# A change to a kernel

A Trainium2 kernel in raw Bass. Each change is traced through the code before it is run; then its result is given, and at the end why.

## The inputs

From the reference program:

~~~python
kernel_name = 'mk_lm_tower_d2_tok_ids1024_r4_046d5b'
~~~

The reference program's inputs, by name, type and shape:

~~~text
x: int32 [4, 512]
L0_tok_tok_emb: float32 [50257, 256]
L0_tok_pos_emb: float32 [5000, 256]
L0_tok_W_in: float32 [4, 1024, 256]
L0_tok_conv_w: float32 [4, 512, 1, 4]
L0_tok_conv_b: float32 [4, 512]
L0_tok_W_B: float32 [4, 64, 512]
L0_tok_W_C: float32 [4, 512, 64]
L0_tok_D_vec: float32 [4, 512]
L0_tok_W_out: float32 [4, 256, 512]
L0_tok_ln_g: float32 [4, 256]
L0_tok_ln_b: float32 [4, 256]
L0_attn_in_proj_w: float32 [256, 1024]
L0_attn_conv_w: float32 [512, 1, 4]
L0_attn_conv_b: float32 [512]
L0_attn_x_proj_w: float32 [512, 33]
L0_attn_dt_w: float32 [512]
L0_attn_dt_b: float32 [512]
L0_attn_A_log: float32 [512, 16]
L0_attn_D: float32 [512]
L0_attn_out_proj_w: float32 [512, 256]
L0_ffn_slot_query: float32 [1, 16, 256]
L0_ffn_d_Wq: float32 [256, 256]
L0_ffn_d_Wk: float32 [256, 256]
L0_ffn_d_Wv: float32 [256, 256]
L0_ffn_d_Wo: float32 [256, 256]
L0_ffn_d_bq: float32 [256]
L0_ffn_d_bk: float32 [256]
L0_ffn_d_bv: float32 [256]
L0_ffn_d_bo: float32 [256]
L0_ffn_c_Wq: float32 [256, 256]
L0_ffn_c_Wk: float32 [256, 256]
L0_ffn_c_Wv: float32 [256, 256]
L0_ffn_c_Wo: float32 [256, 256]
L0_ffn_c_bq: float32 [256]
L0_ffn_c_bk: float32 [256]
L0_ffn_c_bv: float32 [256]
L0_ffn_c_bo: float32 [256]
L0_ffn_e_ln_g: float32 [16, 256]
L0_ffn_e_ln_b: float32 [16, 256]
L0_ffn_e_W1: float32 [16, 256, 1024]
L0_ffn_e_b1: float32 [16, 1024]
L0_ffn_e_Wg: float32 [16, 256, 1024]
L0_ffn_e_bg: float32 [16, 1024]
L0_ffn_e_W2: float32 [16, 1024, 256]
L0_ffn_e_b2: float32 [16, 256]
L1_attn_in_proj_w: float32 [1024, 256]
L1_attn_conv_w: float32 [512, 64, 4]
L1_attn_conv_b: float32 [512]
L1_attn_ln_g: float32 [512]
L1_attn_ln_b: float32 [512]
L1_attn_fc_w: float32 [256, 512]
L1_attn_fc_b: float32 [256]
L1_attn_cproj_w: float32 [512, 256]
L1_attn_cproj_b: float32 [512]
L1_attn_out_w: float32 [256, 512]
L1_ffn_Wg: float32 [8, 256]
L1_ffn_W1: float32 [8, 704, 256]
L1_ffn_W2: float32 [8, 256, 704]
L1_ffn_W3: float32 [8, 704, 256]
~~~

## The kernel

This version passes the check below. Parts that the changes do not touch are left out, as marked.

~~~python
from contextlib import ExitStack
import numpy as np
import concourse.bass as bass
from concourse import mybir
ALU = mybir.AluOpType
ACT = mybir.ActivationFunctionType
F32 = mybir.dt.float32
I32 = mybir.dt.int32
U32 = mybir.dt.uint32
F32R = mybir.dt.float32r
AX = mybir.AxisListType
P = 128
D = 256
KD = D // P
B = 4
T = 512
TT = T // P
INNER = 512
MI = INNER // P
# ... lines 20 to 26 left out
        mm = pe.matmul(out, a, b, start=(start and i == 0), stop=(stop and i == len(terms) - 1))
    return mm
def token_stage(nc, K, a):
    L, N, DECAY, INP = 4, 64, 0.95, 0.05
    with ExitStack() as ctx:
        sem = lambda n: K["sem"](n)
        sb = lambda n, s, d=F32: ctx.enter_context(nc.sbuf_tensor(n, s, d))
        h, ident, bank = K["h"], K["ident"], K["bank"]
        w_in, w_in_high, w_in_low = sb("w_in", [P, KD, 2 * INNER]), sb("w_in_high", [P, KD, 2 * INNER], F32R), sb("w_in_low", [P, KD, 2 * INNER], F32R)
        w_b = sb("w_b", [P, MI, N])
        w_c, w_c5, w_c_high, w_c_low = sb("w_c", [N, INNER]), sb("w_c5", [N, INNER]), sb("w_c_high", [N, INNER], F32R), sb("w_c_low", [N, INNER], F32R)
        w_out = sb("w_out", [P, MI, D])
        par, taps, d_vec = sb("par", [P, L, 6 * MI]), sb("taps", [P, 5 * MI]), sb("d_vec", [P, MI])
        ln_g, ln_b = sb("ln_g", [P, D]), sb("ln_b", [P, D])
        decay = sb("decay", [N, T])
        xT, u, sg, hs, yg = sb("xT", [P, 2, 2, KD, T], F32R), sb("u", [P, 2, MI, T]), sb("sg", [P, 2, MI, T]), sb("hs", [N, T]), sb("yg", [P, 2, MI, T])
# ... lines 43 to 45 left out
        acc, yt = sb("acc", [P, 2, T]), sb("yt", [P, 2, T])
# ... lines 47 to 58 left out
        p_psum, p_tap, p_conv1, p_conv2, p_conv, u_ready = sem("p_psum"), sem("p_tap"), sem("p_conv1"), sem("p_conv2"), sem("p_conv"), sem("u_ready")
        g_psum, g_ready = sem("g_psum"), sem("g_ready")
        bu_psum, hs_ready = sem("bu_psum"), sem("hs_ready")
        y_psum, yt_ready, yg_ready = sem("y_psum"), sem("yt_ready"), sem("yg_ready")
        o_psum, z_ready, stats, var, veps, rstd_ready, xg_ready, x_ready = (
            sem("o_psum"), sem("z_ready"), sem("stats"), sem("var"), sem("veps"), sem("rstd_ready"), sem("xg_ready"), sem("x_ready"))
# ... lines 65 to 77 left out
        def _(sp):
# ... lines 79 to 144 left out
        def _(pe):
# ... lines 146 to 150 left out
            def step(l, s, n, new, mid, old, last):
# ... lines 152 to 172 left out
                if old:
# ... lines 174 to 180 left out
                    for j in range(2):
# ... lines 182 to 185 left out
                        mm.then_inc(o_psum, 1)
# ... lines 187 to 206 left out
        def _(act):
            def step(l, s, n, new, mid, old, last):
                def state_high():
                    at(act, hs_made, n)
                    at(act, y_psum, (n - 2) * MI)
                    act.activation(hs_parts[:, (s + 1) % 2, 0, :], hs[:, :], ACT.Copy).then_inc(hs_high, 1)
# ... lines 213 to 216 left out
                def split_w_in():
                    act.wait_ge(w_in_loaded, l * 16 + 16)
                    at(act, g_psum, n * MI)
                    act.activation(w_in_high[:, :, :], w_in[:, :, :], ACT.Copy).then_inc(w_in_split, 1)
# ... lines 221 to 224 left out
                for k in range(KD):
                    act.activation(xT[:, s % 2, 0, k, :], bank[PT[k]][:, :], ACT.Copy).then_inc(xT_high, 1)
                if not isinstance(l, int) and s == 0:
                    split_w_in()
                if s == 1:
                    act.wait_ge(w_c_loaded, l * 16 + 16)
                    at(act, y_psum, n * MI - MI)
                    act.activation(w_c5[:, :], w_c[:, :], ACT.Copy, scale=INP).then_inc(w_c_scaled, 1)
                    at(act, w_c_scaled, l + 1)
                    act.activation(w_c_high[:, :], w_c5[:, :], ACT.Copy).then_inc(w_c_split, 1)
                def silu_u(m):
# ... lines 236 to 238 left out
                    act.activation(u[:, s % 2, m, :], acc[:, m % 2, :], ACT.Silu).then_inc(u_ready, 1)
# ... lines 240 to 244 left out
                act.activation(high[:, s % 2, :], split[:, s % 2, :], ACT.Copy).then_inc(e_high, 1)
# ... lines 246 to 261 left out
        def _(dve):
# ... lines 263 to 270 left out
            def split_w_in(l):
                at(dve, w_in_split, l * 2 + 1)
                dve.tensor_tensor(w_in_low[:, :, :], w_in[:, :, :], w_in_high[:, :, :], ALU.subtract).then_inc(w_in_split, 1)
# ... lines 274 to 280 left out
            def step(l, s, n, new, mid, old, last):
# ... lines 282 to 339 left out
                if new:
                    if s == 0:
                        at(dve, taps_set, l + 1)
                    for m in range(MI):
                        pb = bank[PP[m % 2]]
                        for j, before, done in ((1, p_tap, p_conv1), (2, p_conv1, p_conv2), (3, p_conv2, p_conv)):
                            at(dve, before, n * MI + m + 1)
                            dve.scalar_tensor_tensor(acc[:, m % 2, j:T], pb[:, 0:T - j], taps[:, 4 * m + 3 - j:4 * m + 4 - j],
                                                     acc[:, m % 2, j:T], ALU.mult, ALU.add).then_inc(done, 1)
# ... lines 349 to 357 left out
        def _(pool):
            ident, ones = K["ident"], K["ones"]
            pool.memset(ident[:, :], 0.0).then_inc(filled, 1)
# ... lines 361 to 377 left out
            def gate(n, s, ms):
                for m in ms:
                    at(pool, yt_ready, n * MI + m + 1)
                    at(pool, g_ready, n * MI + m + 1)
                    pool.tensor_tensor(yg[:, s % 2, m, :], yt[:, m % 2, :], sg[:, s % 2, m, :], ALU.mult).then_inc(yg_ready, 1)
# ... lines 383 to 397 left out
class Norm:
    def __init__(self, ctx, nc, K, name, banks):
        sem = lambda n: K["sem"](f"{name}_{n}")
        sb = lambda n, s: ctx.enter_context(nc.sbuf_tensor(f"{name}_{n}", s, F32))
        self.h, self.ident, self.K = K["h"], K["ident"], K
# ... lines 403 to 405 left out
        self.xn, self.xT = sb("xn", [P, TT, D]), sb("xT", [P, KD, T])
# ... lines 407 to 409 left out
    def dve_stats(self, dve, b, hb=None):
        hb = b if hb is None else hb
# ... lines 412 to 427 left out
    def dve_apply(self, dve, b, hb=None):
        hb = b if hb is None else hb
# ... lines 430 to 449 left out
def need(eng, sem, done):
    if done > 0:
        eng.wait_ge(sem, done)
def scan_stage(nc, K, a):
    S, LIM, SURE = 16, 10000.0, 9000.0
    G = B * S
    AHEAD = 6
    with ExitStack() as ctx:
        sem = lambda n: K["sem"]("s2_" + n)
        sb = lambda n, s, d=F32: ctx.enter_context(nc.sbuf_tensor("s2_" + n, s, d))
        h, ident, bank = K["h"], K["ident"], K["bank"]
        DB, HB, X6, X7 = 3, 3, 6, 7
        nm = Norm(ctx, nc, K, "s2n", (bank[X6], bank[X7]))
        w_in, w_x, w_dt, w_out = sb("w_in", [P, KD, 2 * INNER]), sb("w_x", [P, MI, 33]), sb("w_dt", [P, MI, P]), sb("w_out", [P, MI, D])
        par = sb("par", [P, 16 + 4 * MI])
        a_log, neg_a = sb("a_log", [P, MI, S]), sb("neg_a", [P, MI, S])
        acc, xc, sz = sb("acc", [P, MI, T]), sb("xc", [P, 2, MI, T]), sb("sz", [P, 2, MI, T])
        pre, soft = sb("pre", [P, MI, T]), sb("soft", [P, MI, T])
        dt, bc = sb("dt", [P, 2, MI, T]), sb("bc", [P, 2, TT, 2 * S])
        dtxT, w = sb("dtxT", [P, 2, TT, INNER]), sb("w", [P, 2, TT, INNER])
        dA, part = sb("dA", [P, AHEAD, T]), sb("part", [P, 2, INNER])
        hs, y = sb("hs", [P, 2, MI, T]), sb("y", [P, 2, TT, INNER])
        dtx, y2 = soft, pre
        yg = sb("yg", [P, MI, T])
        a_inv, xmax, dtmax, reach, absmax, allmax, bound, clips = sb("a_inv", [P, MI]), sb("xmax", [P, MI]), sb("dtmax", [P, MI]), sb("reach", [P, MI]), sb("absmax", [P, 2]), sb("allmax", [1, 2]), sb("bound", [1, 1]), sb("clips", [1, 1], I32)
        step_sum = sb("step_sum", [P, MI])
        absmax_psum = sem("absmax_psum")
        bnd, absmax_ready, allmax_ready, clips_ready = sem("bnd"), sem("absmax_ready"), sem("allmax_ready"), sem("clips_ready")
        loaded, neg_a_ready, w_dt_ready = sem("loaded"), sem("neg_a_ready"), sem("w_dt_ready")
        p_psum, p_tap, p_conv1, p_conv2, p_conv, xc_ready = sem("p_psum"), sem("p_tap"), sem("p_conv1"), sem("p_conv2"), sem("p_conv"), sem("xc_ready")
        z_psum, z_taken, sz_ready = sem("z_psum"), sem("z_taken"), sem("sz_ready")
        bc_psum, bc_ready, raw_psum = sem("bc_psum"), sem("bc_ready"), sem("raw_psum")
        pre_ready, abs_ready, exp_ready, ln_ready, dt_ready, dtx_ready = (
            sem("pre_ready"), sem("abs_ready"), sem("exp_ready"), sem("ln_ready"), sem("dt_ready"), sem("dtx_ready"))
        dtxT_psum, dtxT_ready = sem("dtxT_psum"), sem("dtxT_ready")
        w_pool, w_act, dA_ready, dBx_psum, hs_ready, hsT_psum, y_added = (
            sem("w_pool"), sem("w_act"), sem("dA_ready"), sem("dBx_psum"), sem("hs_ready"), sem("hsT_psum"), sem("y_added"))
        part_ready, part_added = sem("part_ready"), sem("part_added")
# ... lines 488 to 493 stand in the diff
            start(sp, *nm.sems)
            for to, src in ((w_in[:, :, :], a["s2_in"]), (w_x[:, :, :], a["s2_x"]), (w_out[:, :, :], a["s2_out"]),
                            (par[:, :], a["s2_par"]), (a_log[:, :, :], a["s2_alog"])):
# ... lines 497 to 529 stand in the diff
                mm.then_inc(bc_psum, 1)
# ... lines 531 to 536 stand in the diff
                    need(pe, dtxT_ready, n * TT + t - 1)
                for k in range(MI):
                    mm = pe.transpose(bank[(X6, X7)[t % 2]][:, k * P:(k + 1) * P], dtx[:, k, t * P:(t + 1) * P], ident[:, :])
                mm.then_inc(dtxT_psum, 1)
            def turn_bounds(n):
                need(pe, dtxT_ready, (n + 1) * TT)
                need(pe, absmax_ready, (n + 1) * 2)
                for i in range(2):
                    mm = pe.transpose(bank[X7][0:1, i * P:(i + 1) * P], absmax[:, i:i + 1], ident[:, :])
                mm.then_inc(absmax_psum, 1)
            def turn_input(g, c):
# ... lines 548 to 551 left out
                for t in range(TT):
                    mm = pe.transpose(input_bank(g, c)[:, t * P:(t + 1) * P], w[:, g % 2, t, c * P:(c + 1) * P], ident[:, :])
                mm.then_inc(dBx_psum, 1)
            def turn_state(g, t):
                need(pe, hs_ready, (g + 1) * MI)
                if t % 2 == 0:
                    need(pe, part_ready, 2 * g + t // 2 - 1)
                else:
                    need(pe, y_added, 2 * g + t // 2)
                for c in range(MI):
                    mm = pe.transpose(state_bank(g, t)[:, c * P:(c + 1) * P], hs[:, g % 2, c, t * P:(t + 1) * P], ident[:, :])
# ... lines 563 to 584 stand in the diff
            def beside(b, q):
                n, before = b + 1, b - 1
                if before >= 0 and 5 <= q < 9:
                    turn_y(before, q - 5)
                if before >= 0 and q in (16, 17):
# ... lines 590 to 598 left out
                if q in (14, 19, 24, 29):
                    project_z(n, (q - 14) // 5)
                if q == 36:
                    raw_dt(n, (0, 1))
                if q == 37:
                    raw_dt(n, (2, 3))
                if q == 38:
                    state_factors(n)
                if 50 <= q < 54:
# ... lines 608 to 624 stand in the diff
                for q in range(S * MI):
                    g, k = b * S + q // MI, q % MI
                    if k < MI - 1 and g:
                        turn_state(g - 1, k + 1)
                    if k == MI - 1:
                        turn_state(g, 0)
                    ahead = g * MI + k + DB
                    if ahead < G * MI:
                        turn_input(ahead // MI, ahead % MI)
# ... lines 634 to 641 stand in the diff
        def _(act):
# ... lines 643 to 659 stand in the diff
            def softplus_in(n, m):
# ... lines 661 to 666 stand in the diff
            def softplus_exp(n, m):
                need(act, abs_ready, n * MI + m + 1)
                act.activation(soft[:, m, :], soft[:, m, :], ACT.Exp, scale=-1.0).then_inc(exp_ready, 1)
            def softplus_ln(n, m):
                need(act, exp_ready, n * MI + m + 1)
                act.activation(soft[:, m, :], soft[:, m, :], ACT.Ln, bias=1.0).then_inc(ln_ready, 1)
            def take_dtx(n, t):
                need(act, dtxT_psum, n * TT + t + 1)
                act.activation(dtxT[:, n % 2, t, :], bank[(X6, X7)[t % 2]][:, :], ACT.Copy).then_inc(dtxT_ready, 1)
            def decay(g, c):
                b = g // S
                need(act, dt_ready, (b + 1) * MI)
                need(act, hs_ready, g * MI + c - AHEAD + 1)
                act.activation(dA[:, (g * MI + c) % AHEAD, :], dt[:, b % 2, c, :], ACT.Exp, scale=neg_a[:, c, g % S:g % S + 1]).then_inc(dA_ready, 1)
            def scale_state(g, t):
                b, s = g // S, g % S
                need(act, hsT_psum, g * TT + t + 1)
                if s == 0:
                    need(act, yT_psum, (b - 1) * MI)
                    to = y[:, b % 2, t, :]
                else:
                    need(act, part_added, (b * (S - 1) + s - 2) * 2 + t // 2 + 1 if s > 1 else b * (S - 1) * 2)
                    to = part[:, t // 2, :]
                act.activation(to, state_bank(g, t)[:, :], ACT.Copy, scale=bc[:, b % 2, t, S + s:S + s + 1]).then_inc(part_ready, 1)
            def weigh(g, t):
                b = g // S
# ... lines 693 to 695 left out
                act.activation(w[:, g % 2, t, :], dtxT[:, b % 2, t, :], ACT.Copy, scale=bc[:, b % 2, t, g % S:g % S + 1]).then_inc(w_act, 1)
            def beside(b, q):
                n = b + 1
                if n == B:
                    return
                if q == 11:
                    nm.act_copy(act, n)
                if q in (13, 18, 23, 28):
                    tap(n, (q - 13) // 5)
# ... lines 705 to 714 stand in the diff
                    softplus_exp(n, q - 38)
                if q == 42:
                    for m in range(MI):
                        softplus_ln(n, m)
                if 51 <= q < 55:
                    take_dtx(n, q - 51)
            nm.act_copy(act, 0)
            act.wait_ge(loaded, 80)
# ... lines 723 to 739 stand in the diff
                for t in (2, 3):
                    weigh(g, t)
                if g == 0:
                    for c in range(MI):
                        decay(0, c)
            for b in range(B):
                for q in range(S * MI):
                    g, k = b * S + q // MI, q % MI
                    if g + 1 < G:
                        decay(g + 1, k)
                    if k % 2 and g:
                        scale_state(g - 1, k)
# ... lines 752 to 765 stand in the diff
                dve.tensor_copy(bc[:, n % 2, :, :].rearrange("p t s -> p (t s)"), bank[X7][:, 0:TT * 2 * S]).then_inc(bc_ready, 1)
            def largest_x(n):
                need(dve, xc_ready, (n + 1) * MI)
                need(dve, bnd, n * 4)
                dve.tensor_reduce(xmax[:, :], xc[:, n % 2, :, :], AX.X, ALU.max, apply_absolute_value=True).then_inc(bnd, 1)
            def largest_factor(n):
# ... lines 772 to 783 stand in the diff
                dve.tensor_tensor(dtmax[:, :], reach[:, :], xmax[:, :], ALU.mult).then_inc(bnd, 1)
                need(dve, bnd, (n + 1) * 4)
                dve.tensor_reduce(absmax[:, 0:1], dtmax[:, :], AX.X, ALU.max).then_inc(absmax_ready, 1)
            def surely_small(n):
                need(dve, absmax_psum, n + 1)
                dve.tensor_reduce(allmax[:, :], bank[X7][0:1, 0:2 * P].rearrange("p (i c) -> p i c", i=2), AX.X, ALU.max).then_inc(allmax_ready, 1)
                need(dve, allmax_ready, n + 1)
                dve.tensor_tensor(bound[:, :], allmax[0:1, 0:1], allmax[0:1, 1:2], ALU.mult).then_inc(clips_ready, 1)
                need(dve, clips_ready, n * 2 + 1)
# ... lines 793 to 803 stand in the diff
                need(dve, hsT_psum, (g - 1) * TT)
                dve.tensor_tensor_scan(hs[:, g % 2, c, :], dA[:, (g * MI + c) % AHEAD, :], input_bank(g, c)[:, :], 0.0, ALU.mult, ALU.add).then_inc(hs_ready, 1)
            def clipped_scan(g, c):
                need(dve, dA_ready, g * MI + c + 1)
                need(dve, dBx_psum, g * MI + c + 1)
# ... lines 809 to 817 left out
            def add_y(g, t):
                b, s = g // S, g % S
                need(dve, hsT_psum, g * TT + t + 1)
                factor, state = bc[:, b % 2, t, S + s:S + s + 1], state_bank(g, t)[:, :]
                if s == 0:
# ... lines 823 to 829 stand in the diff
                if before >= 0 and 7 <= q < 11:
                    gate_y(before, q - 7)
                if before >= 0 and q in (18, 23):
                    residual(before, (q - 18) // 5)
                if n == B:
                    return
                if q == 0:
                    nm.dve_stats(dve, n)
                if q == 2:
                    nm.dve_apply(dve, n)
# ... lines 840 to 854 left out
            def all_states(b, clipped):
                for q in range(S * MI):
                    g, k = b * S + q // MI, q % MI
# ... lines 858 to 861 left out
            nm.dve_stats(dve, 0)
            nm.dve_apply(dve, 0)
            dve.wait_ge(loaded, 80)
            dve.tensor_scalar(a_log[:, :, :], a_log[:, :, :], -6.0, 6.0, ALU.max, ALU.min).then_inc(neg_a_ready, 1)
            for k in range(MI):
                dve.tensor_scalar(w_dt[:, k, :], K["ones"][:, :], w_x[:, k, 0:1], None, ALU.mult).then_inc(w_dt_ready, 1)
            dve.wait_ge(neg_a_ready, 2)
            dve.tensor_reduce(a_inv[:, :], neg_a[:, :, :], AX.X, ALU.min).then_inc(w_dt_ready, 1)
            dve.wait_ge(w_dt_ready, MI + 1)
            dve.reciprocal(a_inv[:, :], a_inv[:, :]).then_inc(w_dt_ready, 1)
            dve.wait_ge(w_dt_ready, MI + 2)
            dve.tensor_scalar(neg_a[:, :, :], neg_a[:, :, :], -1.0, None, ALU.mult).then_inc(neg_a_ready, 1)
# ... lines 874 to 884 stand in the diff
                dve.wait_ge(clips_ready, b * 2 + 2)
                dve.memset(nm.spare[:, :], 0.0)
                sure = dve.value_load(clips[0:1, 0:1], min_val=0, max_val=1)
                with dve.If(sure == 1):
# ... lines 889 to 898 stand in the diff
        @block.gpsimd
        def _(pool):
            def weigh(g, t):
                b = g // S
                need(pool, bc_ready, b + 1)
                need(pool, dtxT_ready, (b + 1) * TT)
                need(pool, dBx_psum, (g - 1) * MI)
                pool.tensor_tensor(w[:, g % 2, t, :], dtxT[:, b % 2, t, :], bc[:, b % 2, t, g % S:g % S + 1].broadcast_to([P, INNER]), ALU.mult).then_inc(w_pool, 1)
            def add_part(g, t):
                b, s = g // S, g % S
                if s == 0:
                    return
                need(pool, part_ready, 2 * g + t // 2 + 1)
                need(pool, part_added, (b * (S - 1) + s - 2) * 2 + t // 2 + 1 if s > 1 else 0)
                pool.tensor_tensor(y[:, b % 2, t, :], y[:, b % 2, t, :], part[:, t // 2, :], ALU.add).then_inc(part_added, 1)
            def weigh_x(n, m):
                need(pool, dt_ready, n * MI + m + 1)
                need(pool, xc_ready, n * MI + m + 1)
                pool.tensor_tensor(dtx[:, m, :], dt[:, n % 2, m, :], xc[:, n % 2, m, :], ALU.mult).then_inc(dtx_ready, 1)
            def gate(n, c):
# ... lines 919 to 921 left out
                pool.tensor_tensor(yg[:, c, :], y2[:, c, :], sz[:, n % 2, c, :], ALU.mult).then_inc(yg_ready, 1)
            def beside(b, q):
# ... lines 924 to 928 left out
                if q == 1:
                    nm.pool_rstd(pool, n)
                if 46 <= q < 50:
                    weigh_x(n, q - 46)
            nm.pool_rstd(pool, 0)
# ... lines 934 to 938 left out
            for b in range(B):
                for q in range(S * MI):
                    g, k = b * S + q // MI, q % MI
                    if k % 2 == 0 and g + 2 < G:
                        weigh(g + 2, k // 2)
                    beside(b, q)
                    if k == 2 and g:
                        add_part(g - 1, 1)
# ... lines 947 to 955 stand in the diff
    HS, R, KF = H * NS, B * NS, F // P
    G, GW = 4, 32
    NQ = NS // G
    with ExitStack() as ctx:
        sem = lambda n: K["sem"]("s3_" + n)
        sb = lambda n, s, d=F32: ctx.enter_context(nc.sbuf_tensor("s3_" + n, s, d))
        h, ident, bank = K["h"], K["ident"], K["bank"]
# ... lines 963 to 966 left out
        W1, Wg, W2 = sb("W1", [P, G, KD, F]), sb("Wg", [P, G, KD, F]), sb("W2", [P, G, KF, D])
        st, mv, ve, rstd, spare = sb("st", [P, B, TT, 6]), sb("mv", [P, B, TT, 2]), sb("ve", [P, B, TT]), sb("rstd", [P, B, TT]), sb("spare", [P, 1])
        xn, xT = sb("xn", [P, 3, TT, D]), sb("xT", [P, B, KD, T])
        qT = xT
# ... lines 971 to 978 left out
        pre, ug = xn[:, 0:2, :, :].rearrange("p c t d -> p (c t d)"), xn[:, 2:3, :, :].rearrange("p c t d -> p (c t d)")
# ... lines 980 to 1004 left out
        cpT_psum, cpT_ready, c_psum, hb_ready, h_ready = (sem(n) for n in ("cpT_psum", "cpT_ready", "c_psum", "hb_ready", "h_ready"))
# ... lines 1006 to 1010 left out
        def _(sp):
            for to, src in ((slotT[:, :, :], a["s3_slotT"]), (wts["dWq"][:, :, :], a["s3_dWq"]), (cols[:, :, :], a["s3_cols"]),
                            (mask[:, :, :], a["s3_mask"]), (wts["dWkT"][:, :, :], a["s3_dWkT"])):
                sp.dma_start(to, src).then_inc(first_loaded, 16)
            for n in ("dWv", "dWo", "cWq", "cWk", "cWv", "cWo"):
                sp.dma_start(wts[n][:, :, :], a["s3_" + n]).then_inc(loaded, 16)
            for to, src in ((e_b2[:, :, :], a["s3_b2"]), (rows[:, :, :], a["s3_rows"]), (c_bo[:, :], a["s3_cbo"].broadcast_to([P, D]))):
                sp.dma_start(to, src).then_inc(loaded, 16)
            sp.dma_start(e_bias[:, :], a["s3_bias"][:, :]).then_inc(bias_loaded, 16)
            for q in range(NQ):
                for w, name, done, used in ((W1, "s3_W1", W1_loaded, 4 * q - 2), (Wg, "s3_Wg", Wg_loaded, 4 * q)):
                    need(sp, u_psum, used)
                    for g in range(G):
                        sp.dma_start(w[:, g, :, :], a[name][q * G + g]).then_inc(done, 16)
                need(sp, y_psum, q)
                for g in range(G):
                    sp.dma_start(W2[:, g, :, :], a["s3_W2"][q * G + g]).then_inc(W2_loaded, 16)
        @block.tensor
        def _(pe):
            def keep_busy(n):
                for _ in range(n):
                    pe.matmul(bank[7][:, 0:P], ident[:, :], ident[:, :], start=True, stop=True)
# ... lines 1033 to 1123 left out
            for q in range(NQ):
                need(pe, q_ready, KD * min(q + 2, B))
                for j, (w, there) in enumerate(((W1, W1_loaded), (Wg, Wg_loaded))):
# ... lines 1127 to 1131 left out
                    pe.wait_ge(there, (q + 1) * (16 * G))
# ... lines 1133 to 1145 left out
                pe.wait_ge(W2_loaded, (q + 1) * (16 * G))
# ... lines 1147 to 1205 left out
        def _(act):
# ... lines 1207 to 1217 left out
            def copy_probs(b):
                for q in range(2):
                    act.wait_ge(prT_psum, 2 * b + q + 1)
                    need(act, g_psum, b)
                    act.activation(prT[:, 2 * q:2 * q + 2, :], bank[4 + q][:, :], ACT.Copy).then_inc(prT_ready, 1)
            def copy_mixed(b):
                act.wait_ge(g_psum, b + 1)
                need(act, v_psum, b)
                act.activation(gT[:, :, :], bank[6][:, :], ACT.Copy).then_inc(g_ready, 1)
            def copy_query(b):
                act.wait_ge(q_psum, b + 1)
                for m in range(KD):
                    act.activation(qT[:, b, m, :], bank[2 * min(b, 1) + m][:, :], ACT.Identity, bias=cols[:, m, 3:4]).then_inc(q_ready, 1)
# ... lines 1231 to 1242 left out
            for k in range(KD):
                act.activation(oT[:, k, :, :], bank[5][:, k * R:(k + 1) * R].rearrange("p (b s) -> p s b", b=B), ACT.Copy).then_inc(jact, 1)
            copy_query(1)
            act.wait_ge(jpe, 3)
            for k in range(KD):
                act.activation(hT[:, k, :, :], bank[6][:, k * R:(k + 1) * R].rearrange("p (b s) -> p s b", b=B), ACT.Copy).then_inc(jact, 1)
            for q in range(NQ):
                for c in range(4):
                    act.wait_ge(u_psum, q * 4 + c + 1)
                    need(act, ug_ready, q * 2)
                    act.activation(pre[:, c * 512:(c + 1) * 512], bank[c][:, :], ACT.Silu).then_inc(silu_ready, 1)
                for c in range(2):
                    act.wait_ge(ugT_psum, q * 2 + c + 1)
                    need(act, y_psum, q)
                    act.activation(ugT[:, 4 * c:4 * c + 4, :], bank[4 + c][:, :], ACT.Copy).then_inc(ugT_ready, 1)
# ... lines 1258 to 1263 left out
            def copy_slot_outputs(b):
                act.wait_ge(vw_psum, b + 1)
                need(act, c_psum, 2 * (b - 1))
                act.activation(vw[b % 2], bank[4][:, :].rearrange("p (g d) -> p g d", g=2), ACT.Copy).then_inc(vw_ready, 1)
            def copy_cross(b):
                for g in range(2):
                    act.wait_ge(cpT_psum, 2 * b + g + 1)
                    need(act, c_psum, 2 * (b - 1))
                    act.activation(cpT[b % 2][:, g, :], bank[4 + g][:, :], ACT.Copy).then_inc(cpT_ready, 1)
# ... lines 1273 to 1279 left out
        def _(dve):
# ... lines 1281 to 1422 left out
            def residual(b):
                dve.wait_ge(hb_ready, b + 1)
                for q in range(2):
                    dve.wait_ge(c_psum, 2 * b + q + 1)
                    hb = h[:, b, 2 * q:2 * q + 2, :].rearrange("p t d -> p (t d)")
# ... lines 1428 to 1443 left out
        def _(pool):
# ... lines 1445 to 1452 left out
            for b in range(B):
                pool.wait_ge(xn_ready, b + 1)
                hb = h[:, b, :, :]
# ... lines 1456 to 1460 left out
class Route:
    E, XW = 8, D + 2
# ... lines 1463 to 1465 left out
        self.h, self.ident, self.ones, self.eps, self.mhalf, self.X = K["h"], K["ident"], K["ones"], K["eps"], K["mhalf"], K["expert_rows"]
# ... lines 1467 to 1472 left out
        self.den, self.rden, self.hot, self.both = sb("den", [P, TT]), sb("rden", [P, TT]), sb("hot", [P, 2, TT, E]), sb("both", [P, TT, E])
        self.before, self.place, self.pick = sb("before", [P, TT + 1, E]), sb("place", [P, TT, E]), sb("pick", [P, 2, TT, E])
# ... lines 1475 to 1484 left out
        for to, src in ((self.wg[:, :, :], a["s5_wg"]), (self.tri[:, :], a["s5_tri"]), (self.iota_e[:, :], a["s5_iota_e"]),
                        (self.first_row[:, :, :], a["s5_first_row"]), (self.tok[:, :], a["s5_tok"])):
# ... lines 1487 to 1606 left out
def conv_stage(nc, K, a):
    TAPS, H1 = 4, T + 3
    with ExitStack() as ctx:
        sem = lambda n: K["sem"]("s4_" + n)
        sb = lambda n, s, d=F32: ctx.enter_context(nc.sbuf_tensor("s4_" + n, s, d))
        h, ident, bank = K["h"], K["ident"], K["bank"]
        nm = Norm(ctx, nc, K, "s4n", (bank[0], bank[1]))
        w_in, w_cv, w_fc, w_cp, w_out = (sb("w_in", [P, KD, 2 * INNER]), sb("w_cv", [P, MI, TAPS, P]), sb("w_fc", [P, MI, D]),
# ... lines 1615 to 1619 left out
        par = sb("par", [P, 4 * MI + KD])
# ... lines 1621 to 1628 left out
        X, pad = K["expert_rows"], sb("pad", [P, D + 2])
# ... lines 1630 to 1633 left out
        rnT_psum, rnT_ready, f_psum, f_ready, cp_psum, r2_ready, o_psum, h_ready = (
# ... lines 1635 to 1637 left out
        def _(sp):
# ... lines 1639 to 1660 left out
        def _(pe):
# ... lines 1662 to 1744 left out
        def _(act):
# ... lines 1746 to 1786 left out
        def _(dve):
# ... lines 1788 to 1820 left out
            for b in range(B):
# ... lines 1822 to 1867 left out
                for g in range(2):
                    at(dve, o_psum, b * 2 + g + 1)
                    hb = h[:, b, 2 * g:2 * g + 2, :].rearrange("p t d -> p (t d)")
                    dve.tensor_tensor(hb, bank[OUT[g]][:, :], hb, ALU.add).then_inc(h_ready, 1)
        @block.gpsimd
        def _(pool):
# ... lines 1874 to 1893 left out
def expert_stage(nc, K, a, out):
# ... lines 1895 to 1897 left out
    XR, YR = 5, 3
    XW = D + 2
    FC = [(i * P, min(P, F - i * P)) for i in range(-(-F // P))]
    with ExitStack() as ctx:
        sem = lambda n: K["sem"]("s5_" + n)
        sb = lambda n, s, d=F32: ctx.enter_context(nc.sbuf_tensor("s5_" + n, s, d))
        h, ident, bank = K["h"], K["ident"], K["bank"]
        X = K["expert_rows"]
# ... lines 1906 to 1913 left out
        xt, xT = sb("xt", [P, XR, XW]), sb("xT", [P, 3, 2, KD, P], F32R)
# ... lines 1915 to 1921 left out
        y_added = sem("y_added")
        block = ctx.enter_context(nc.Block())
        @block.sync
        def _(sp):
# ... lines 1926 to 1942 left out
        def _(pe):
            def keep_busy(n):
                for _ in range(n):
                    pe.matmul(bank[5][:, 0:P], ident[:, :], ident[:, :], start=True, stop=True)
# ... lines 1947 to 2002 left out
        def _(act):
# ... lines 2004 to 2010 left out
            def silu(i):
                act.wait_ge(h_psum, 3 * i + 2)
                need(act, hh_ready, i)
                act.activation(s1[:, 0:512], bank[0][:, :], ACT.Silu)
                act.activation(s1[:, 512:F], bank[1][:, 0:F - 512], ACT.Silu).then_inc(s1_ready, 1)
# ... lines 2016 to 2032 left out
        def _(dve):
# ... lines 2034 to 2100 left out
        def _(pool):
# ... lines 2102 to 2120 left out
def write_out(nc, K, out):
    with nc.semaphore("out_written") as out_written, nc.Block() as block:
        @block.sync
        def _(sp):
            sp.dma_start(out.rearrange("b (t p) d -> p b t d", p=P), K["h"][:, 0:B, :, :]).then_inc(out_written, 16)
            sp.wait_ge(out_written, 16)
def program(nc, a, out):
    with ExitStack() as ctx:
        sb = lambda n, s, d=F32: ctx.enter_context(nc.sbuf_tensor(n, s, d))
        K = {"h": sb("h", [P, B + 1, TT, D]), "ident": sb("ident", [P, P]), "ones": sb("ones", [P, P]), "mhalf": sb("mhalf", [P, 16]), "eps": sb("eps", [P, 16]),
             "bank": [ctx.enter_context(nc.psum_tensor(f"bank{i}", [P, 512], F32)) for i in range(8)]}
# ... lines 2132 to 2136 left out
        K["expert_rows"] = nc.dram_tensor("expert_rows", (8 * B * T + 8 * P, D + 2), F32, kind="Internal").ap()
        K["expert_parts"] = nc.dram_tensor("expert_parts", (4, B, 2, P, 2176), F32, kind="Internal").ap()
# ... lines 2139 to 2148 left out
def kernel(**inputs):
# ... lines 2150 to 2152 left out
    L = 4
# ... lines 2154 to 2218 left out
~~~

## The check

Each version is built for the chip and then run in the instruction-level simulator with its race detector on. The run must end, and the outputs must be finite and agree with the reference within bounds. A version can fail by a data race, a semaphore race, a deadlock, NaN or inf, wrong values, a read of memory that it has not written, or a refusal by the build. The simulator fills memory that was never written with NaN and refuses most reads of bytes that still belong to an earlier tile.

## Change 1, to the kernel above

~~~diff
--- before.py
+++ after.py
@@ -488,6 +488,10 @@
         yT_psum, y2_ready, yg_ready, o_psum, h_ready = sem("yT_psum"), sem("y2_ready"), sem("yg_ready"), sem("o_psum"), sem("h_ready")
         input_bank = lambda g, c: bank[(g * MI + c) % DB]
         state_bank = lambda g, t: bank[DB + (g * TT + t) % HB]
+        x_bank = lambda n, m: bank[X6 if n else m]
+        z_bank = lambda n, m: bank[X7 if n else (4, 5, 0, 1)[m]]
+        y_bank = lambda n, c: bank[(X6, X7)[c % 2] if n < B - 1 else (X6, X7, 0, 1)[c]]
+        o_bank = lambda n, i: bank[X7 if n < B - 1 else 4 + i]
         block = ctx.enter_context(nc.Block())
         @block.sync
         def _(sp):
@@ -497,33 +501,40 @@
                 sp.dma_start(to, src).then_inc(loaded, 16)
         @block.tensor
         def _(pe):
+            def keep_busy(n, to):
+                for _ in range(n):
+                    pe.matmul(bank[to][:, 0:P], ident[:, :], ident[:, :], start=True, stop=True)
             def turn_norm(n):
                 need(pe, y2_ready, (n - 1) * MI)
                 nm.pe_turn(pe, n)
             def project_x(n, m):
-                need(pe, p_conv, n * MI + m)
+                if n:
+                    need(pe, p_conv, n * MI + m)
                 if m == 0:
                     at(pe, nm.xT_ready, n + 1)
                 for k in range(KD):
-                    mm = pe.matmul(bank[X6][:, :], w_in[:, k, m * P:(m + 1) * P], nm.xT[:, k, :], start=(k == 0), stop=(k == KD - 1))
+                    mm = pe.matmul(x_bank(n, m)[:, :], w_in[:, k, m * P:(m + 1) * P], nm.xT[:, k, :], start=(k == 0), stop=(k == KD - 1))
                 mm.then_inc(p_psum, 1)
             def project_z(n, m):
-                need(pe, z_taken, n * MI + m)
+                if n:
+                    need(pe, z_taken, n * MI + m)
+                elif m >= 2:
+                    need(pe, p_conv, m - 1)
                 if m == 0:
                     at(pe, nm.xT_ready, n + 1)
                 elif n >= 2:
                     need(pe, h_ready, (n - 2) * 2 + min(m, 2))
                 for k in range(KD):
-                    mm = pe.matmul(bank[X7][:, :], w_in[:, k, INNER + m * P:INNER + (m + 1) * P], nm.xT[:, k, :], start=(k == 0), stop=(k == KD - 1))
+                    mm = pe.matmul(z_bank(n, m)[:, :], w_in[:, k, INNER + m * P:INNER + (m + 1) * P], nm.xT[:, k, :], start=(k == 0), stop=(k == KD - 1))
                 mm.then_inc(z_psum, 1)
             def raw_dt(n, ks):
-                need(pe, xc_ready, (n + 1) * MI)
+                need(pe, xc_ready, n * MI + ks[-1] + 1)
                 for k in ks:
                     mm = pe.matmul(bank[X6][:, :], w_dt[:, k, :], xc[:, n % 2, k, :], start=(k == 0), stop=(k == MI - 1))
                 if ks[-1] == MI - 1:
                     mm.then_inc(raw_psum, 1)
             def state_factors(n):
-                need(pe, sz_ready, (n + 1) * MI)
+                need(pe, sz_ready, (n + 1) * MI if n else 0)
                 for t in range(TT):
                     for k in range(MI):
                         mm = pe.matmul(bank[X7][:, t * 2 * S:(t + 1) * 2 * S], xc[:, n % 2, k, t * P:(t + 1) * P], w_x[:, k, 1:33], start=(k == 0), stop=(k == MI - 1))
@@ -531,6 +542,7 @@
             def turn_dtx(n, t):
                 if t < 2:
                     need(pe, dtx_ready, (n + 1) * MI)
+                    need(pe, pre_ready, (n + 1) * MI)
                     need(pe, abs_ready, (n + 1) * MI)
                     need(pe, bc_ready, n + 1)
                 else:
@@ -563,22 +575,22 @@
                 mm.then_inc(hsT_psum, 1)
             def turn_y(n, c):
                 if c == 0:
-                    need(pe, y_added, (n + 1) * (S * 2))
-                    need(pe, part_added, (n + 1) * (S - 1) * 2)
+                    need(pe, y_added, (n + 1) * (S * 2) + (2 if n == B - 1 else 0))
+                    need(pe, part_added, (n + 1) * (S - 1) * 2 - (2 if n == B - 1 else 0))
                     need(pe, allmax_ready, min(n + 2, B))
-                elif c >= 2:
+                elif c >= 2 and n < B - 1:
                     need(pe, y2_ready, n * MI + c - 1)
                 for t in range(TT):
-                    mm = pe.transpose(bank[(X6, X7)[c % 2]][:, t * P:(t + 1) * P], y[:, n % 2, t, c * P:(c + 1) * P], ident[:, :])
+                    mm = pe.transpose(y_bank(n, c)[:, t * P:(t + 1) * P], y[:, n % 2, t, c * P:(c + 1) * P], ident[:, :])
                 mm.then_inc(yT_psum, 1)
             def output(n, q, taken):
                 if q == 0:
                     need(pe, yg_ready, (n + 1) * MI)
-                if q % 2 == 0:
+                if q % 2 == 0 and n < B - 1:
                     need(pe, z_taken, taken)
                     need(pe, h_ready, n * 2 + q // 2)
                 for k in range(MI):
-                    mm = pe.matmul(bank[X7][:, (q % 2) * D:(q % 2 + 1) * D], yg[:, k, q * P:(q + 1) * P], w_out[:, k, :],
+                    mm = pe.matmul(o_bank(n, q // 2)[:, (q % 2) * D:(q % 2 + 1) * D], yg[:, k, q * P:(q + 1) * P], w_out[:, k, :],
                                    start=(k == 0), stop=(k == MI - 1))
                 if q % 2:
                     mm.then_inc(o_psum, 1)
@@ -608,17 +620,26 @@
                     turn_dtx(n, q - 50)
                 if q == 55:
                     turn_bounds(n)
+            keep_busy(14, 5)
             nm.pe_turn(pe, 0)
             pe.wait_ge(loaded, 80)
-            pe.wait_ge(w_dt_ready, MI)
             for m in range(MI):
                 project_x(0, m)
+            pe.wait_ge(w_dt_ready, MI)
+            raw_dt(0, (0,))
+            raw_dt(0, (1,))
+            project_z(0, 0)
+            raw_dt(0, (2,))
+            raw_dt(0, (3,))
+            state_factors(0)
+            for m in (1, 2, 3):
                 project_z(0, m)
-            raw_dt(0, range(MI))
-            state_factors(0)
+            keep_busy(16, 4)
             for t in range(TT):
                 turn_dtx(0, t)
             turn_bounds(0)
+            need(pe, p_conv, MI)
+            need(pe, z_taken, MI)
             for c in range(DB):
                 turn_input(0, c)
             for b in range(B):
@@ -634,8 +655,10 @@
                     beside(b, q)
             for t in range(1, TT):
                 turn_state(G - 1, t)
+            keep_busy(8, 2)
             for c in range(MI):
                 turn_y(B - 1, c)
+            keep_busy(14, 2)
             for q in range(TT):
                 output(B - 1, q, B * MI)
         @block.scalar
@@ -643,17 +666,18 @@
             def tap(n, m):
                 need(act, p_psum, n * MI + m + 1)
                 need(act, xc_ready, (n - 1) * MI + m + 1)
-                act.activation(acc[:, m, :], bank[X6][:, :], ACT.Identity,
+                act.activation(acc[:, m, :], x_bank(n, m)[:, :], ACT.Identity,
                                bias=par[:, 16 + m:17 + m], scale=par[:, 4 * m + 3:4 * m + 4]).then_inc(p_tap, 1)
             def take_z(n, m):
                 need(act, z_psum, n * MI + m + 1)
                 need(act, yg_ready, (n - 1) * MI)
-                act.activation(sz[:, n % 2, m, :], bank[X7][:, :], ACT.Copy).then_inc(z_taken, 1)
-            def silu(n, ms):
+                act.activation(sz[:, n % 2, m, :], z_bank(n, m)[:, :], ACT.Copy).then_inc(z_taken, 1)
+            def silu_x(n, ms):
                 for m in ms:
                     need(act, p_conv, n * MI + m + 1)
                     need(act, y2_ready, (n - 1) * MI)
                     act.activation(xc[:, n % 2, m, :], acc[:, m, :], ACT.Silu).then_inc(xc_ready, 1)
+            def silu_z(n, ms):
                 for m in ms:
                     need(act, z_taken, n * MI + m + 1)
                     act.activation(sz[:, n % 2, m, :], sz[:, n % 2, m, :], ACT.Silu).then_inc(sz_ready, 1)
@@ -661,6 +685,10 @@
                 need(act, raw_psum, n + 1)
                 need(act, yg_ready, (n - 1) * MI)
                 need(act, dt_ready, n * MI)
+                if n == 0:
+                    need(act, pre_ready, m + 1)
+                    act.activation(soft[:, m, :], pre[:, m, :], ACT.Abs).then_inc(abs_ready, 1)
+                    return
                 act.activation(pre[:, m, :], bank[X6][:, :], ACT.Identity, bias=par[:, 24 + m:25 + m], scale=par[:, 20 + m:21 + m]).then_inc(pre_ready, 1)
                 need(act, dtxT_psum, n * TT)
                 act.activation(soft[:, m, :], bank[X6][:, :], ACT.Abs, bias=par[:, 24 + m:25 + m], scale=par[:, 20 + m:21 + m]).then_inc(abs_ready, 1)
@@ -705,10 +733,14 @@
                 if q in (15, 20, 25, 30):
                     take_z(n, (q - 15) // 5)
                 if q == 23:
-                    silu(n, (0, 1))
+                    silu_x(n, (0, 1))
+                    if n == 1:
+                        silu_z(0, range(MI))
+                    silu_z(n, (0, 1))
                     act.preload_act_table_set("natural_log_exp_and_others")
                 if q == 33:
-                    silu(n, (2, 3))
+                    silu_x(n, (2, 3))
+                    silu_z(n, (2, 3))
                     act.preload_act_table_set("natural_log_exp_and_others")
                 if 38 <= q < 42:
                     softplus_in(n, q - 38)
@@ -723,17 +755,23 @@
             act.wait_ge(neg_a_ready, 1)
             act.activation(neg_a[:, :, :], a_log[:, :, :], ACT.Exp).then_inc(neg_a_ready, 1)
             act.wait_ge(neg_a_ready, 3)
-            for m in range(MI):
-                tap(0, m)
-                take_z(0, m)
-            silu(0, range(MI))
+            act.preload_act_table_set("silu_and_others")
+            tap(0, 0)
+            tap(0, 1)
+            silu_x(0, (0,))
+            tap(0, 2)
+            tap(0, 3)
+            for m in (1, 2, 3):
+                silu_x(0, (m,))
             act.preload_act_table_set("natural_log_exp_and_others")
             for m in range(MI):
                 softplus_in(0, m)
-            for m in range(MI):
                 softplus_exp(0, m)
-            for m in range(MI):
-                softplus_ln(0, m)
+                if m:
+                    softplus_ln(0, m - 1)
+                    take_z(0, m - 1)
+            softplus_ln(0, MI - 1)
+            take_z(0, MI - 1)
             for t in range(TT):
                 take_dtx(0, t)
             for g in range(2):
@@ -752,14 +790,12 @@
                     beside(b, q)
                     if k % 2 and g + 2 < G:
                         weigh(g + 2, 2 + k // 2)
-            for t in (1, 3):
-                scale_state(G - 1, t)
         @block.vector
         def _(dve):
             def convolve(n, m, i):
                 got, done = ((p_tap, p_conv1), (p_conv1, p_conv2), (p_conv2, p_conv))[i - 1]
                 need(dve, got, n * MI + m + 1)
-                dve.scalar_tensor_tensor(acc[:, m, i:T], bank[X6][:, 0:T - i], par[:, 4 * m + 3 - i:4 * m + 4 - i],
+                dve.scalar_tensor_tensor(acc[:, m, i:T], x_bank(n, m)[:, 0:T - i], par[:, 4 * m + 3 - i:4 * m + 4 - i],
                                          acc[:, m, i:T], ALU.mult, ALU.add).then_inc(done, 1)
             def take_factors(n):
                 need(dve, bc_psum, n + 1)
@@ -772,12 +808,23 @@
                 need(dve, bc_ready, n + 1)
                 need(dve, absmax_psum, n)
                 dve.tensor_reduce(absmax[:, 1:2], bc[:, n % 2, :, 0:S], AX.XY, ALU.max, apply_absolute_value=True).then_inc(absmax_ready, 1)
+            def step_in(n, m):
+                need(dve, raw_psum, n + 1)
+                dve.tensor_scalar(pre[:, m, :], bank[X6][:, :], par[:, 20 + m:21 + m], par[:, 24 + m:25 + m], ALU.mult, ALU.add).then_inc(pre_ready, 1)
             def step_size(n, m):
+                if n == 0:
+                    need(dve, pre_ready, m + 1)
                 need(dve, ln_ready, n * MI + m + 1)
                 dve.scalar_tensor_tensor(dt[:, n % 2, m, :], pre[:, m, :], 0.0, soft[:, m, :], ALU.max, ALU.add).then_inc(dt_ready, 1)
+            def largest_of(n, m):
+                need(dve, dt_ready, n * MI + m + 1)
+                i = dve.tensor_reduce(dtmax[:, m:m + 1], dt[:, n % 2, m, :], AX.X, ALU.max)
+                if m == MI - 1:
+                    i.then_inc(bnd, 1)
             def largest_step(n):
-                need(dve, dt_ready, (n + 1) * MI)
-                dve.tensor_reduce(dtmax[:, :], dt[:, n % 2, :, :], AX.X, ALU.max).then_inc(bnd, 1)
+                if n:
+                    need(dve, dt_ready, (n + 1) * MI)
+                    dve.tensor_reduce(dtmax[:, :], dt[:, n % 2, :, :], AX.X, ALU.max).then_inc(bnd, 1)
                 need(dve, bnd, n * 4 + 2)
                 dve.tensor_tensor(reach[:, :], dtmax[:, :], a_inv[:, :], ALU.add).then_inc(bnd, 1)
                 need(dve, bnd, n * 4 + 3)
@@ -793,11 +840,11 @@
                 dve.tensor_scalar(clips[:, :], bound[:, :], SURE, None, ALU.is_le).then_inc(clips_ready, 1)
             def gate_y(n, c):
                 need(dve, yT_psum, n * MI + c + 1)
-                dve.scalar_tensor_tensor(y2[:, c, :], xc[:, n % 2, c, :], par[:, 28 + c:29 + c], bank[(X6, X7)[c % 2]][:, :], ALU.mult, ALU.add).then_inc(y2_ready, 1)
+                dve.scalar_tensor_tensor(y2[:, c, :], xc[:, n % 2, c, :], par[:, 28 + c:29 + c], y_bank(n, c)[:, :], ALU.mult, ALU.add).then_inc(y2_ready, 1)
             def residual(n, i):
                 need(dve, o_psum, n * 2 + i + 1)
                 hb = h[:, n, 2 * i:2 * i + 2, :].rearrange("p t d -> p (t d)")
-                dve.tensor_tensor(hb, bank[X7][:, :], hb, ALU.add).then_inc(h_ready, 1)
+                dve.tensor_tensor(hb, o_bank(n, i)[:, :], hb, ALU.add).then_inc(h_ready, 1)
             def scan(g, c):
                 need(dve, dA_ready, g * MI + c + 1)
                 need(dve, dBx_psum, g * MI + c + 1)
@@ -823,7 +870,10 @@
                     need(dve, yT_psum, (b - 1) * MI)
                     dve.tensor_scalar(y[:, b % 2, t, :], state, factor, None, ALU.mult).then_inc(y_added, 1)
                 else:
-                    need(dve, y_added, 2 * (g - 1) + t // 2 + 1)
+                    if t % 2:
+                        need(dve, part_added, (b * (S - 1) + s - 2) * 2 + t // 2 + 1)
+                    else:
+                        need(dve, y_added, 2 * (g - 1) + t // 2 + 1)
                     dve.scalar_tensor_tensor(y[:, b % 2, t, :], state, factor, y[:, b % 2, t, :], ALU.mult, ALU.add).then_inc(y_added, 1)
             def beside(b, q):
                 n, before = b + 1, b - 1
@@ -874,11 +924,16 @@
             for m in range(MI):
                 for i in (1, 2, 3):
                     convolve(0, m, i)
+            for m in range(MI):
+                step_in(0, m)
             largest_x(0)
             take_factors(0)
             largest_factor(0)
             for m in range(MI):
                 step_size(0, m)
+                if m:
+                    largest_of(0, m - 1)
+            largest_of(0, MI - 1)
             largest_step(0)
             surely_small(0)
             for b in range(B):
@@ -889,10 +944,19 @@
                     all_states(b, False)
                 with dve.Else():
                     all_states(b, True)
-            for t in (0, 2):
+            for t in range(TT):
                 add_y(G - 1, t)
-            for c in range(MI):
-                gate_y(B - 1, c)
+            def last_gate(c):
+                need(dve, y2_ready, (B - 1) * MI + c + 1)
+                need(dve, sz_ready, B * MI)
+                need(dve, o_psum, (B - 1) * 2)
+                dve.tensor_tensor(yg[:, c, :], y2[:, c, :], sz[:, (B - 1) % 2, c, :], ALU.mult).then_inc(yg_ready, 1)
+            gate_y(B - 1, 0)
+            gate_y(B - 1, 1)
+            gate_y(B - 1, 2)
+            last_gate(1)
+            gate_y(B - 1, 3)
+            last_gate(3)
             for i in range(2):
                 residual(B - 1, i)
             dve.wait_ge(h_ready, 2 * B)
@@ -947,9 +1011,7 @@
                     if k == 0 and g > 1:
                         add_part(g - 2, 3)
             add_part(G - 2, 3)
-            for t in (1, 3):
-                add_part(G - 1, t)
-            for c in range(MI):
+            for c in (0, 2):
                 gate(B - 1, c)
 def slot_stage(nc, K, a):
     H, NS, F = 16, 16, 1024
~~~

### Trace

1. Hunks in diff order.
 - Bank lambdas: `x_bank`, `z_bank`, `y_bank`, `o_bank` move block 0's projections and block 3's tail onto banks 0 to 5.
 - PE helpers: `keep_busy(n, to)` writes columns 0:128 of a bank. `project_x`/`project_z` get new waits for n=0. `raw_dt` waits per slice, and `state_factors(0)` has no wait.
 - `turn_dtx`: adds a `pre_ready` wait. `turn_y`/`output`: new counts and banks.
 - PE prologue reordered, with `keep_busy(14, 5)`, `keep_busy(16, 4)`, and two waits before `turn_input`. PE tail: `keep_busy(8, 2)` and `keep_busy(14, 2)`.
 - ACT: silu split in two, `softplus_in(0, m)` reads `pre`, `take_z(0, m)` interleaved, `silu_z(0, ...)` deferred to q=23, final `scale_state` removed.
 - DVE: `step_in`, `largest_of`, `add_y` for odd t, `last_gate`. Pool: last gates only c=0,2, last `add_part` removed.

2. Block 0 x banks. `project_x(0, m)` writes banks 0,1,2,3 without a p_conv wait. Each bank is written once here, and `tap(0, m)` waits `p_psum >= m+1`. `convolve(0, m, 1)` waits p_tap >= m+1, then the chain p_conv1, p_conv2, p_conv. `keep_busy(14, 5)` touches bank 5 before any product of this stage is put there; the later writer of bank 5 is `project_z(0, 1)`, also on PE, whose matmuls complete in program order.

3. Block 0 z banks: `(4, 5, 0, 1)[m]`. m=0 goes to bank 4, m=1 to bank 5. m=2 reuses bank 0 after `need(pe, p_conv, 1)`, the end of the third convolution of x slice 0. m=3 reuses bank 1 after p_conv >= 2. Both old readers, tap and convolutions, are finished at those counts.

4. Bank 6 at n=0. `raw_dt(0,(0,))` waits xc_ready >= 1, up to (3,) with 4. `mm.then_inc(raw_psum, 1)` fires only for the last slice. start is set at k=0 and stop at k=3; `project_z(0, 0)` stands between but writes bank 4, so the group's bits in bank 6 survive. `step_in` reads bank 6 on DVE after raw_psum >= 1, and `turn_dtx(0, 0)` waits pre_ready >= 4 before it overwrites it. Bank 7 is written by `state_factors(0)`, and bc_ready is awaited before `turn_dtx(0, 1)`.

5. Does the second filler land on live data? PE order is: `project_z(0, 0)`, `raw_dt(0, (2,))`, `raw_dt(0, (3,))`, `state_factors(0)`, `project_z(0, 1..3)`, then `keep_busy(16, 4)`. Its matmul is `bank[to][:, 0:P]` with `start=True`, so sixteen identity products overwrite columns 0:128 of bank 4. Bank 4 holds z slice 0. Its reader is `take_z(0, 0)`: `act.activation(sz[:, n % 2, m, :], z_bank(n, m)[:, :], ACT.Copy)`, which reads all 512 columns of bank 4.

6. Is there a wait from that read to the filler? PE's waits between `project_z(0, 0)` and the filler are xc_ready >= 3, xc_ready >= 4, p_conv >= 1 and p_conv >= 2. None names z_taken. On ACT, `take_z(0, 0)` stands after all `silu_x`, `softplus_in(0, 0)`, `softplus_exp(0, 0)`, `softplus_in(0, 1)`, `softplus_exp(0, 1)` and `softplus_ln(0, 0)`. So xc_ready = 4 is reached before the ACT read is even issued. `need(pe, z_taken, MI)` comes only after `turn_bounds(0)`, too late for the filler.

7. Does the opposite order exist, filler before read? `take_z(0, 0)` waits `z_psum >= 1`, met by `project_z(0, 0)`. The softplus chain before it waits raw_psum >= 1 and pre_ready, met by PE work ahead of `project_z(0, 1)`. The filler increments nothing, and no later PE increment is awaited by ACT before this read. Thus no order exists either way. It is a PE write against an ACT read of the same bytes, and of the same bank and quadrants, which the Trainium skill's PSUM page also names as a collision. In time the filler will probably run first, since ACT still owes several activations and DVE its `step_in`, so `sz` columns 0:128 of slice 0 would hold identity values.

8. Remaining block 0 counts. `largest_x` makes bnd 1, and the last `largest_of` makes it 2, matching `need(dve, bnd, n * 4 + 2)`. pre_ready gets 4 from DVE for n=0 and then 4 per block from ACT, whose n=1 use comes after dt_ready >= 4. `silu_z(0, range(MI))` waits z_taken 1 to 4, already reached, and puts sz_ready at 4 before block 1's; `state_factors(1)` waits 8.

9. Tail, g=63. state banks for t=0..3 are 3,4,5,3. `turn_state(63, 1)` waits y_added >= 126, t=2 waits part_ready >= 126 (the full total of g=0..62), t=3 waits y_added >= 127, which is `add_y(63, 0)`. Nothing stalls. `add_y(63, 1)` waits part_added >= (45 + 13)*2 + 1 = 117, t=3 waits 118; the total without g=63 is 45*2 + 14*2 = 118. `turn_y(3, 0)` waits y_added >= 130, which is 126 + 4, and part_added >= 118.

10. Tail banks. The fillers on bank 2 follow hs_ready >= 256, so the scans have left banks 0 to 2. `y_bank(3, c)` uses 6,7,0,1. `o_bank(3, i)` uses 4,5, whose last reads are covered by y_added >= 130. `last_gate` does c=1,3 and Pool c=0,2, giving yg_ready 16. The body of Pool's `gate` wait is left out; no claim rests on it.

11. Weighing. The tail and the rest of the prologue add up; nothing traced deadlocks or reads unwritten bytes. The fault is `keep_busy(16, 4)` over the unread z slice in bank 4, unordered on every schedule. It would also corrupt values, but the race detector is expected to meet it first, as an unordered PE write and ACT read of bank 4.

Verdict before the run: it fails with a data race (chance of passing: 4 in 100).

### Result

The version failed with a data race.

~~~text
PsumBankConflict: PSUM bank conflict (core 0): Activation READ(bank4) and the earlier PE WRITE(bank4) both use PSUM bank 4, partitions 0-31, and nothing orders them: the earlier instruction is PE instruction #1467 and engine Activation is only synchronized with PE instructions through #1444.
Prior Instruction I-2998 :  PE Matmult out=[dt.float32@bank4_set:[[512, 128], [1, 128]]] in=[dt.float32@ident_set:[[128, 128], [1, 128]], dt.float32@ident_set:[[128, 128], [1, 128]]] start_tensor_calc=True stop_tensor_calc=True tile_size=(128, 128) tile_position=(0, 0) 
Current Instruction I-6479 : ACT Activation wait:S[s2_z_psum]>=1 out=[dt.float32@s2_sz_set:[[4096, 128], [1, 512]]] in=[dt.float32@bank4_set:[[512, 128], [1, 512]], 0, 1, 0] func=ActivationFunctionType.Copy  update:S[s2_z_taken]++1
~~~

## Trying a fix

Steps 5 to 7 found it: PE instruction #1467 is a filler product of `keep_busy(16, 4)`, I-6479 is `take_z(0, 0)`, and Activation is synchronized only through #1444. The filler needs a dead bank: bank 2, once `p_conv` reaches 3.

~~~diff
--- before.py
+++ after.py
@@ -635,5 +635,6 @@
             for m in (1, 2, 3):
                 project_z(0, m)
-            keep_busy(16, 4)
+            need(pe, p_conv, 3)
+            keep_busy(16, 2)
             for t in range(TT):
                 turn_dtx(0, t)
~~~

Bank 2 holds x slice 2, whose last reader is `convolve(0, 2, 3)`, behind the tap and earlier convolutions; it raises `p_conv` to 3. Its next writer, `turn_input(0, 2)`, follows on PE. The convolutions need no later PE work, so the added wait cannot deadlock. z slice 0 stays intact. The tail counts agree with the trace; left-out lines and a hidden second conflict are the remaining risk. Chance of passing: 85 in 100.

The patched version passed the check.

The run confirms the cure in the simulator only, as the patched version was not run on a chip. The filler keeps its place and count; only its bank moves, and no overlap is given up. `need(pe, p_conv, 3)` adds no order: `raw_dt(0, (3,))` has already awaited `xc_ready >= 4`, and `silu_x(0, (3,))` raises that count after `p_conv >= 4`. The bank number is the cure.

## Why change 1 failed

The deciding rule, from the message and the Trainium skill's PSUM page, is that accesses of two engines to one bank and quadrant need an order.

Before the change no filler stood here, and every z slice went through bank 7. There `need(pe, z_taken, n * MI + m)` held the next product until the earlier slice had been copied.

A chip would be harmed: a filler that runs before the copy replaces columns 0:128, and an overlap is the collision that the page describes.

The trace in hindsight. The verdict before the run was right, by the true cause. Steps 5 to 7 decided it, and they hold.

Step 1 misstates two details. At n=0 `project_x` loses its `p_conv` wait and gains none, as step 2 has it. `y_bank` keeps the first two slices of block 3 on banks 6 and 7, as step 10 has it.

The message bears out step 7's guess that the filler comes first, since it calls the PE write the earlier one.

The patched version keeps the rest of the change and passes. That settles the doubts about the block 0 banks, the counts and the tail as far as the check reaches. Step 10 left the Pool `gate` wait open because its lines are not printed.

To carry over. When dummy matmuls are added to keep the tensor engine busy, list what their PSUM bank holds at that point under any new bank assignment. Then find the order, by a wait on PE or through other waits, that puts every other engine's last access to those contents before the first dummy write.
